# Three-layer GCN then graph attention, each with residual layer norm

A Trainium2 kernel in Tile, and a series of changes to it. Each change is traced through the code, then its result is given.

The kernel handles 64 graphs as 32 pairs, and each 2×2 block product is formed from seven products in `seven`, summed in PSUM banks. For each pair, `front` and `back` compute the three GCN layers and the first layer norm, `gather` multiplies by the adjacency, `attention` forms scores and values from weights streamed through `ring`, and `finish` does the softmax, the second norm and the store. These stages are Python generators, and a string of letters decides the order in which their steps are written, so that neighbouring pairs interleave. `tc.manual_schedule` names PE, DVE, Activation, Pool and SP, so each of them keeps the order of the code. Large SBUF tiles share tags with one or two slots, and a tile's first write waits until the slot's earlier tile has had its last use.

## The reference

~~~python
import numpy as np
import jax
import jax.numpy as jnp
def _softmax(x, axis=-1):
    return jax.nn.softmax(x, axis=axis)
def _gelu(x):
    return jax.nn.gelu(x, approximate=True)
def _silu(x):
    return jax.nn.silu(x)
def _sigmoid(x):
    return jax.nn.sigmoid(x)
def _layernorm(x, axis=-1, eps=1e-5):
    m = jnp.mean(x, axis=axis, keepdims=True)
    v = jnp.var(x, axis=axis, keepdims=True)
    return (x - m) / jnp.sqrt(v + eps)
def _scatter_add(tgt, idx, src, axis=0):
    return tgt.at[idx].add(src)
def _segment_sum(src, seg, n):
    return jax.ops.segment_sum(src, seg, n)
kernel_name = 'mk_adj_resnorm_d2_adj_512_ad221b'
def setup_inputs(seed: int = 0):
    np.random.seed(seed)
    _w = jnp.asarray
    def _rec_inputs():
        import jax
        import jax.numpy as jnp
        _gk = jax.random.key(seed)
        x = -0.0003929 + 0.9999 * jax.random.normal(jax.random.fold_in(_gk, 1), (64, 256, 512), jnp.float32)
        _w = (1.0 + jnp.arange(256, dtype=jnp.float32)) ** -0.5
        _w = _w / _w.mean()
        _pij = jnp.clip(0.125 * _w[:, None] * _w[None, :], 0.0, 1.0)
        _a = jax.random.uniform(jax.random.fold_in(_gk, 2), (64, 256, 256)) < _pij
        _a = jnp.logical_or(_a, jnp.swapaxes(_a, -1, -2))
        _a = jnp.logical_or(_a, jnp.eye(256, dtype=bool))
        _af = _a.astype(jnp.float32)
        _af = _af * jax.random.uniform(jax.random.fold_in(_gk, 3), (64, 256, 256), jnp.float32, 0.05, 1)
        adj = _af
        _nm = jnp.ones((64, 256), dtype=bool)
        nodemask = jnp.where(_nm, 1.0, 0.0).astype(jnp.float32)
        return x, adj, nodemask
    x, adj, nodemask = _rec_inputs()
    def _L0_gnn_setup():
        import jax, jax.numpy as jnp
        import numpy as np
        B, N, F_IN, F_HID, F_OUT = (32, 1024, 512, 512, 512)
        def _gcn_layer(x, adj, W, b):
            support = jnp.einsum('bnf,fh->bnh', x, W)
            return jnp.einsum('bnm,bmh->bnh', adj, support) + b
        key = jax.random.key(seed)
        ks = jax.random.split(key, 8)
        def xavier(k, fan_in, fan_out):
            bound = float(np.sqrt(6.0 / (fan_in + fan_out)))
            return jax.random.uniform(k, (fan_in, fan_out), jnp.float32, -bound, bound)
        return {'batch_graph': jax.random.normal(ks[0], (B, N, F_IN), jnp.float32), 'adj': jax.random.uniform(ks[1], (B, N, N), jnp.float32), 'W1': xavier(ks[2], F_IN, F_HID), 'b1': jnp.zeros((F_HID,), jnp.float32), 'W2': xavier(ks[3], F_HID, F_HID), 'b2': jnp.zeros((F_HID,), jnp.float32), 'W3': xavier(ks[4], F_HID, F_OUT), 'b3': jnp.zeros((F_OUT,), jnp.float32)}
    _L0_gnn_all = _L0_gnn_setup()
    _L0_gnn_in = {k: v for k, v in _L0_gnn_all.items() if k in ('W1', 'b1', 'W2', 'b2', 'W3', 'b3', )}
    del _L0_gnn_all
    def _L1_gnn_setup():
        import jax, jax.numpy as jnp
        import numpy as np
        B, N, IN_DIM, ATT_DIM = (2, 8192, 512, 512)
        key = jax.random.key(seed)
        k1, k2, k3, k4 = jax.random.split(key, 4)
        X = jax.random.normal(k1, (B, N, IN_DIM), dtype=jnp.float32)
        adj = jax.random.uniform(k2, (B, N, N), dtype=jnp.float32)
        mask = jnp.ones((B, N), dtype=jnp.float32)
        Wqk = jax.random.normal(k3, (IN_DIM, 2 * ATT_DIM), dtype=jnp.float32) / np.sqrt(IN_DIM)
        Wv = jax.random.normal(k4, (IN_DIM, IN_DIM), dtype=jnp.float32) / np.sqrt(IN_DIM)
        return {'X': X, 'adj': adj, 'mask': mask, 'Wqk': Wqk, 'Wv': Wv}
    _L1_gnn_all = _L1_gnn_setup()
    _L1_gnn_in = {k: v for k, v in _L1_gnn_all.items() if k in ('Wqk', 'Wv', )}
    del _L1_gnn_all
    return {
        "x": x,
        "adj": adj,
        "nodemask": nodemask,
        "L0_gnn_W1": _L0_gnn_in["W1"],
        "L0_gnn_b1": _L0_gnn_in["b1"],
        "L0_gnn_W2": _L0_gnn_in["W2"],
        "L0_gnn_b2": _L0_gnn_in["b2"],
        "L0_gnn_W3": _L0_gnn_in["W3"],
        "L0_gnn_b3": _L0_gnn_in["b3"],
        "L1_gnn_Wqk": _L1_gnn_in["Wqk"],
        "L1_gnn_Wv": _L1_gnn_in["Wv"],
    }
def reference(x, adj, nodemask, L0_gnn_W1, L0_gnn_b1, L0_gnn_W2, L0_gnn_b2, L0_gnn_W3, L0_gnn_b3, L1_gnn_Wqk, L1_gnn_Wv):
    import jax
    import jax.numpy as jnp
    def _L0_gnn_ref(batch_graph, adj, W1, b1, W2, b2, W3, b3):
        import jax, jax.numpy as jnp
        import numpy as np
        B, N, F_IN, F_HID, F_OUT = (32, 1024, 512, 512, 512)
        def _gcn_layer(x, adj, W, b):
            support = jnp.einsum('bnf,fh->bnh', x, W)
            return jnp.einsum('bnm,bmh->bnh', adj, support) + b
        x = jax.nn.relu(_gcn_layer(batch_graph, adj, W1, b1))
        x = jax.nn.relu(_gcn_layer(x, adj, W2, b2))
        out = _gcn_layer(x, adj, W3, b3)
        return out
    def _L1_gnn_ref(X, adj, mask, Wqk, Wv):
        import jax, jax.numpy as jnp
        import numpy as np
        B, N, IN_DIM, ATT_DIM = (2, 8192, 512, 512)
        qk = X @ Wqk
        q, k = jnp.split(qk, 2, axis=-1)
        v = X @ Wv
        att_dim = q.shape[-1]
        inv_scale = 1.0 / jnp.sqrt(jnp.float32(att_dim))
        k_m = k * mask[:, :, None]
        agg = jnp.einsum('bij,bjd->bid', adj, k_m)
        w = inv_scale * mask * jnp.einsum('bid,bid->bi', q, agg)
        L = jax.nn.softmax(w, axis=1)[:, :, None] * v
        return L
    x = _layernorm(x + _L0_gnn_ref(x, adj, L0_gnn_W1, L0_gnn_b1, L0_gnn_W2, L0_gnn_b2, L0_gnn_W3, L0_gnn_b3), axis=-1)
    x = _layernorm(x + _L1_gnn_ref(x, adj, nodemask, L1_gnn_Wqk, L1_gnn_Wv), axis=-1)
    return x
~~~

## The kernel

This version passes the check below.

~~~python
import math
from contextlib import ExitStack
import concourse.bass as bass
import concourse.tile as tile
from concourse import mybir
from concourse.masks import make_identity
from concourse._compat import with_exitstack
FP = mybir.dt.float32
AF = mybir.ActivationFunctionType
OP = mybir.AluOpType
AX = mybir.AxisListType
P = 128
PAIR = 2
G = PAIR
@with_exitstack
def gcn_then_graph_attention(ctx: ExitStack, tc: tile.TileContext, xT, xN, adjT, mask, W1, b1, W2, b2, W3, b3,
                             WqT, WkT, Wv, out):
    nc = tc.nc
    NPAIR = xT.shape[0]
    N, D = 256, 512
    NH, DC = N // P, D // P
    HD = D // 2
    EPS = 1e-5
    ISCALE = 1.0 / math.sqrt(D)
    KEYS = ("T1", "T2", "T3", "T4")
    const = ctx.enter_context(tc.tile_pool(name="const", bufs=1))
    pool = ctx.enter_context(tc.tile_pool(name="work", bufs=1))
    small = ctx.enter_context(tc.tile_pool(name="small", bufs=2))
    dram = ctx.enter_context(tc.tile_pool(name="dram", bufs=2, space=bass.MemoryType.DRAM))
    psum = ctx.enter_context(tc.tile_pool(name="psum", bufs=8, space=bass.MemoryType.PSUM))
    E = mybir.EngineType
    ctx.enter_context(tc.manual_schedule(engines={E.PE, E.DVE, E.Activation, E.Pool, E.SP}))
    def bank(shape=(P, G, N)):
        return psum.tile(list(shape), FP, name="ps", tag="ps")
    def tmp():
        return pool.tile([P, D], FP, name="tmp", bufs=6)
    def add(o, a, b):
        nc.vector.tensor_tensor(o, a, b, op=OP.add)
    def padd(o, a, b, op=OP.add):
        nc.gpsimd.tensor_tensor(o, a, b, op=op)
    def load_xT(i, between=None):
        t = pool.tile([P, DC, G, N], FP, name="xT", bufs=1)
        src = xT[i].rearrange("p (c g n) -> p c g n", c=DC, g=G)
        if between is None:
            nc.sync.dma_start(t, src)
        else:
            nc.sync.dma_start(t[:, 2:], src[:, 2:])
            between()
            nc.sync.dma_start(t[:, :2], src[:, :2])
        return [t[:, :2], t[:, 2:]]
    def load_adj(i):
        t = pool.tile([P, NH, G, N], FP, name="aT", bufs=2)
        nc.sync.dma_start(t, adjT[i].rearrange("p (k g n) -> p k g n", k=NH, g=G))
        return t
    def load_x(i):
        t = pool.tile([P, G, NH, D], FP, name="x", tag="x", bufs=1)
        nc.sync.dma_start(t, xN[i].rearrange("p (g h f) -> p g h f", g=G, h=NH))
        return t
    def b_steps(B, Ts, eng):
        sub = OP.subtract
        for o, a, b in ((2, B[3], B[1]), (0, B[1], B[0]), (1, B[3], Ts[0]), (3, B[2], Ts[1])):
            eng.tensor_tensor(Ts[o], a, b, op=sub)
            yield
    def b_sums(B, Ts, eng):
        for _ in b_steps(B, Ts, eng):
            pass
    def shaped(shape):
        t = tmp()
        if len(shape) == 2:
            return t
        return t[:, :shape[1] * shape[2]].rearrange("p (a b) -> p a b", a=shape[1])
    def seven(mm, shape, c11, c12, c21, c22, plus=None):
        x = bank(shape)
        mm(1, x, True)
        t1 = shaped(shape)
        nc.scalar.copy(t1, x)
        if plus is not None:
            padd(t1, t1, plus[0])
        yield
        v = bank(shape)
        mm(7, v, True)
        yield
        mm(6, x, False)
        u = shaped(shape)
        nc.scalar.copy(u, x)
        yield
        y = bank(shape)
        mm(2, y, True)
        c11(y, t1)
        yield
        mm(5, x, False)
        q = shaped(shape)
        nc.scalar.copy(q, x)
        if plus is not None:
            padd(q, q, plus[2])
        else:
            c22(v, q)
        yield
        mm(3, x, False)
        if plus is not None:
            c22(v, q)
            padd(u, u, plus[1])
        c12(x)
        yield
        mm(4, v, False)
        c21(v, u)
        yield
    def load_w(w, n):
        q = [tmp().rearrange("p (c f) -> p c f", c=2) if b == 1 else
             const.tile([P, 2, HD], FP, name=f"w{n}_{b}") for b in range(4)]
        ts = [const.tile([P, 2, HD], FP, name=f"w{n}_{s}") for s in KEYS]
        def load(b):
            k, j = 1 - b // 2, b % 2
            nc.sync.dma_start(q[b], w[k * HD:(k + 1) * HD, j * HD:(j + 1) * HD].rearrange("(c p) f -> p c f", p=P))
        def begin():
            for b in (0, 3, 1):
                load(b)
        def end():
            load(2)
            yield from b_steps(q, ts, nc.vector)
            wl[n] = {1: q[0], 2: q[2], 3: q[3], 4: ts[3], 5: ts[0], 6: ts[1], 7: ts[2]}
        return begin, end
    ident = const.tile([P, P], FP, name="ident")
    make_identity(nc, ident)
    def warm(n):
        ps = bank((P, P))
        for _ in range(n):
            nc.tensor.matmul(ps, lhsT=ident, rhs=ident, start=True, stop=True)
    warm(10)
    wl = {}
    begin, end = load_w(W1, 1)
    xTs = load_xT(0, begin)
    for _ in end():
        pass
    aTs = {0: load_adj(0)}
    bcol = []
    for n, b in ((1, b1), (2, b2)):
        t = const.tile([P, DC], FP, name=f"b{n}")
        nc.sync.dma_start(t, b)
        bcol.append(t)
    b3b = const.tile([P, D], FP, name="b3b")
    mask_t = const.tile([P, NH, NPAIR * G], FP, name="mask_t")
    mask_s = const.tile([P, NH, NPAIR * G], FP, name="mask_s")
    eps = const.tile([P, 1], FP, name="eps")
    nc.vector.memset(eps, EPS)
    def prepare():
        for n, w in ((2, W2), (3, W3)):
            begin, end = load_w(w, n)
            begin()
            yield from end()
        aTs[1] = load_adj(1)
        nc.sync.dma_start(b3b, b3.partition_broadcast(P))
        nc.sync.dma_start(mask_t, mask.rearrange("p (h b) -> p h b", h=NH))
        yield
        nc.vector.tensor_scalar(mask_s, mask_t, ISCALE, None, op0=OP.mult)
        yield from make_m()
    OUTER = ((1, 2), (6, 5), (7, 4), (3,))
    INNER = (1, 7, 6, 2, 5, 3, 4)
    STEPS = "ab" * 7 + "cd" * 7
    place = {n: k for k, n in enumerate(n for q in OUTER for n in q)}
    w_dram = [dram.tile([P, 7, len(q), HD], FP, name=f"mv_{k}", bufs=1) for k, q in enumerate(OUTER)]
    uses = []
    for k in STEPS:
        q = "abcd".index(k)
        uses.append((q, sum(u[0] == q for u in uses)))
    RING = 7
    ring = {}
    def fetch(k):
        if k < NPAIR * len(uses):
            q, n = uses[k % len(uses)]
            t = pool.tile([P, 2, HD], FP, name="ring", bufs=RING)
            nc.sync.dma_start(t[:, :len(OUTER[q])], w_dram[q][:, n])
            ring[k] = t
    def make_m():
        wq = pool.tile([P, DC, D], FP, name="wqT", tag="r", bufs=1)
        wk = pool.tile([P, DC, D], FP, name="wkT", tag="T", bufs=1)
        for d in range(DC):
            for t, w in ((wq, WqT), (wk, WkT)):
                nc.sync.dma_start(t[:, d], w[d * P:(d + 1) * P, :])
        m = pool.tile([P, 2, 2, D], FP, name="m", tag="v", bufs=1)
        v = pool.tile([P, 2, 2, D], FP, name="wv", tag="gt", bufs=1)
        nc.sync.dma_start(v, Wv.rearrange("(k c p) f -> p k c f", k=2, p=P))
        yield
        for f in range(DC):
            pt = bank((P, D))
            for d in range(DC):
                for j in range(DC):
                    nc.tensor.matmul(pt[:, j * P:(j + 1) * P], lhsT=wq[:, d, f * P:(f + 1) * P],
                                     rhs=wk[:, d, j * P:(j + 1) * P], start=(d == 0 and j == 0),
                                     stop=(d == DC - 1), skip_group_check=True)
            nc.scalar.copy(m[:, f // 2, f % 2, :], pt)
            yield
        t12 = pool.tile([P, 2, 2, D], FP, name="t12", tag="r", bufs=1)
        t34 = pool.tile([P, 2, 2, D], FP, name="t34", tag="T", bufs=1)
        sub = OP.subtract
        for o, a, b, op in ((t12[:, 0], v[:, 0], m[:, 0], sub), (t12[:, 1], m[:, 1], t12[:, 0], OP.add),
                            (t34[:, 0], m[:, 1], m[:, 0], sub), (t34[:, 1], v[:, 1], t12[:, 1], sub)):
            for c in range(2):
                nc.vector.tensor_tensor(o[:, c], a[:, c], b[:, c], op=op)
                yield
        B = {1: v[:, 0], 2: v[:, 1], 3: m[:, 1], 4: t34[:, 1], 5: t12[:, 0], 6: t12[:, 1], 7: t34[:, 0]}
        at = {n: k for k, n in enumerate(INNER)}
        for q, outer in enumerate(OUTER):
            for k, n in enumerate(outer):
                w = pool.tile([P, 7, HD], FP, name="w7", tag=("Za", "Ia")[place[n] % 2], bufs=1)
                blk = [B[n][:, c, j * HD:(j + 1) * HD] for c in range(2) for j in range(2)]
                for i, b in ((1, blk[0]), (2, blk[2]), (3, blk[3])):
                    nc.scalar.copy(w[:, at[i]], b)
                yield from b_steps(blk, [w[:, at[i]] for i in (5, 6, 7, 4)], nc.vector)
                nc.sync.dma_start(w_dram[q][:, :, k], w)
                yield
        for k in range(RING):
            fetch(k)
    def a_sums(blk, eng=nc.gpsimd):
        S = [pool.tile([P, 2, G, P], FP, name="S", tag="S", bufs=8) for _ in range(4)]
        sub = OP.subtract
        def first():
            eng.tensor_tensor(S[2], blk(0, 0), blk(1, 0), op=sub)
        def rest():
            eng.tensor_tensor(S[0], blk(1, 0), blk(1, 1), op=OP.add)
            eng.tensor_tensor(S[1], S[0], blk(0, 0), op=sub)
        def last():
            eng.tensor_tensor(S[3], blk(0, 1), S[1], op=sub)
        return {1: blk(0, 0), 2: blk(0, 1), 4: blk(1, 1), 5: S[0], 6: S[1], 7: S[2], 3: S[3]}, first, rest, last
    def lower_first(hT):
        return lambda h, k: hT[1 - k][:, :, :, h * P:(h + 1) * P]
    def support(src, w, last=None):
        C = [[pool.tile([P, G, HD], FP, name="sup", tag="sup", bufs=7) for _ in range(2)] for _ in range(2)]
        def mm(n, ps, first):
            for g in range(G):
                for c in range(2):
                    nc.tensor.matmul(ps[:, g], lhsT=src[n][:, c, g], rhs=w[n][:, c],
                                     start=(first and g == 0 and c == 0), stop=(g == G - 1 and c == 1),
                                     skip_group_check=True)
        steps = seven(mm, (P, G, HD), lambda y, t: add(C[0][0], y, t), lambda x: nc.scalar.copy(C[0][1], x),
                      lambda v, t: add(C[1][0], v, t), lambda v, t: add(C[1][1], v, t))
        for _ in range(2):
            next(steps)
            yield
        if last is not None:
            last()
        yield from steps
        return C
    def aggregate(C, aT, b):
        hT = [pool.tile([P, 2, G, N], FP, name="hT", tag="act", bufs=2) for _ in range(2)]
        src, first, rest, last = a_sums(lower_first(hT))
        for c in (2, 3, 0, 1):
            ps = bank()
            for g in range(G):
                for k in range(NH):
                    nc.tensor.matmul(ps[:, g], lhsT=C[k][c // 2][:, g, (c % 2) * P:(c % 2 + 1) * P],
                                     rhs=aT[:, k, g], start=(g == 0 and k == 0), stop=(g == G - 1 and k == NH - 1),
                                     skip_group_check=True)
            nc.scalar.activation(hT[c // 2][:, c % 2], ps, AF.Relu, bias=b[:, c:c + 1])
            if c == 3:
                first()
            if c == 1:
                rest()
            yield
        return src, last
    def adj_sums(aT, put):
        S = pool.tile([P, 4, G, P], FP, name="aS", bufs=1)
        blk = lambda i, k: aT[:, k, :, i * P:(i + 1) * P]
        sub = OP.subtract
        padd(S[:, 0], blk(1, 0), blk(1, 1))
        yield
        padd(S[:, 1], S[:, 0], blk(0, 0), sub)
        yield
        padd(S[:, 2], blk(0, 0), blk(1, 0), sub)
        yield
        padd(S[:, 3], blk(0, 1), S[:, 1], sub)
        put["aS"] = {1: blk(0, 0), 2: blk(0, 1), 4: blk(1, 1), 5: S[:, 0], 6: S[:, 1], 7: S[:, 2], 3: S[:, 3]}
    def t_sums(B):
        T = pool.tile([P, 4, G, HD], FP, name="T", tag="T", bufs=1)
        Ts = [T[:, k] for k in range(4)]
        b_sums((B[0][0], B[0][1], B[1][0], B[1][1]), Ts, nc.gpsimd)
        return Ts
    def adj_times(aS, B, Ts, c11, c12, c21, c22, plus=None):
        mov = {1: B[0][0], 2: B[1][0], 3: B[1][1], 4: Ts[3], 5: Ts[0], 6: Ts[1], 7: Ts[2]}
        def mm(n, ps, first):
            for g in range(G):
                nc.tensor.matmul(ps[:, g], lhsT=aS[n][:, g], rhs=mov[n][:, g], start=(first and g == 0),
                                 stop=(g == G - 1), skip_group_check=True)
        yield from seven(mm, (P, G, HD), c11, c12, c21, c22, plus=plus)
    def inv_std(mvt, n=G):
        sd = small.tile([P, NH, n], FP, name="sd")
        nc.scalar.activation(sd, mvt[:, :, :, 1], AF.Sqrt, bias=eps)
        rs = small.tile([P, NH, n], FP, name="rs")
        nc.vector.reciprocal(rs, sd)
        nb = small.tile([P, NH, n], FP, name="nb")
        nc.vector.scalar_tensor_tensor(nb, mvt[:, :, :, 0], -1.0, rs, op0=OP.mult, op1=OP.mult)
        return rs, nb
    def softmax_rows(w, gs):
        n = len(gs)
        pw = bank((n, N))
        for h in range(NH):
            nc.tensor.transpose(pw[:, h * P:(h + 1) * P], w[:, h, gs[0]:gs[0] + n], ident)
        nmax = small.tile([n, 1], FP, name="nmax")
        nc.vector.tensor_reduce(nmax, pw, AX.X, OP.max, negate=True)
        e = small.tile([n, N], FP, name="e", bufs=1)
        tot = small.tile([n, 1], FP, name="tot")
        nc.scalar.activation(e, pw, AF.Exp, bias=nmax, accum_out=tot)
        rtot = small.tile([n, 1], FP, name="rtot")
        nc.vector.reciprocal(rtot, tot)
        nc.vector.tensor_scalar(e, e, rtot, None, op0=OP.mult)
        return e
    def softmax_cols(sm, gs):
        n = len(gs)
        ps = bank((P, NH, n))
        for h in range(NH):
            nc.tensor.transpose(ps[:, h, :], sm[:, h * P:(h + 1) * P], ident[:n, :n])
        s = small.tile([P, NH, n], FP, name="s", bufs=2)
        nc.vector.tensor_copy(s, ps)
        return s
    def front(i, hT, src, aT, put):
        C = yield from support(src, wl[1])
        if i + 1 < NPAIR:
            put["xT"] = load_xT(i + 1)
        src, last = yield from aggregate(C, aT, bcol[0])
        C = yield from support(src, wl[2], last)
        src, last = yield from aggregate(C, aT, bcol[1])
        put["x"] = load_x(i)
        return (yield from support(src, wl[3], last))
    def sums(i, aT, put):
        fs = [lambda: None] * 3
        if i + 1 < NPAIR:
            put["S"], *fs = a_sums(lower_first(put["xT"]))
        for f in fs:
            f()
            yield
        x = put["x"]
        for g in range(G):
            for h in range(NH):
                padd(x[:, g, h, :], x[:, g, h, :], b3b)
                yield
        yield from adj_sums(aT, put)
    def back(i, C, aS, x, end, put):
        Ts = t_sums(C)
        r = pool.tile([P, G, NH, D], FP, name="r", bufs=1)
        xb = lambda h, j: x[:, :, h, j * HD:(j + 1) * HD]
        rb = lambda h, j: r[:, :, h, j * HD:(j + 1) * HD]
        st = small.tile([P, NH, G, 6], FP, name="st")
        mvt = small.tile([P, NH, G, 2], FP, name="mvt")
        def block(o, a, b, h=None):
            add(o, a, b)
            if h is not None:
                for g in range(G):
                    nc.vector.bn_stats(st[:, h, g], r[:, g, h, :])
                for g in range(G):
                    nc.vector.bn_aggr(mvt[:, h, g], st[:, h, g])
        yield from adj_times(aS, C, Ts, lambda y, t: add(rb(0, 0), y, t), lambda x: block(rb(0, 1), x, xb(0, 1), 0),
                             lambda v, t: block(rb(1, 0), v, t, 1), lambda v, t: add(rb(1, 1), v, t),
                             plus=(xb(0, 0), xb(1, 0), xb(1, 1)))
        rs, nb = inv_std(mvt)
        yield
        b = i * G
        mrs = small.tile([P, NH, G], FP, name="mrs")
        nc.vector.tensor_tensor(mrs, rs, mask_t[:, :, b:b + G], op=OP.mult)
        mnb = small.tile([P, NH, G], FP, name="mnb")
        nc.vector.tensor_tensor(mnb, nb, mask_t[:, :, b:b + G], op=OP.mult)
        xm = pool.tile([P, G, NH, D], FP, name="xm", tag="x", bufs=1)
        def apply(h, g):
            nc.scalar.activation(xm[:, g, h, :], r[:, g, h, :], AF.Identity, scale=mrs[:, h, g:g + 1],
                                 bias=mnb[:, h, g:g + 1])
            nc.vector.tensor_scalar(r[:, g, h, :], r[:, g, h, :], rs[:, h, g:g + 1], nb[:, h, g:g + 1],
                                    op0=OP.mult, op1=OP.add)
        hg = [(h, g) for h in range(NH) for g in range(G)]
        xmb = [[xm[:, :, h, j * HD:(j + 1) * HD] for j in range(2)] for h in range(2)]
        if end:
            warm(20)
            x1T = pool.tile([P, 2, 2, G, N], FP, name="x1T", bufs=1)
            x1b = lambda h, k: x1T[:, k, :, :, h * P:(h + 1) * P]
            for h, g in hg:
                apply(h, g)
            yield
            Ts = t_sums(xmb)
            for h, g in hg:
                yield
                pt = bank((P, 2, 2, P))
                for c in range(DC):
                    nc.tensor.transpose(pt[:, c // 2, c % 2], r[:, g, h, c * P:(c + 1) * P], ident)
                (nc.scalar.copy if h else nc.vector.tensor_copy)(x1T[:, :, :, g, h * P:(h + 1) * P], pt)
        else:
            tr = pool.tile([P, 4, 32, NH, 2, 2, G], FP, name="tr", tag="gt", bufs=1)
            x1T = pool.tile([P, P, NH, 2, 2, G], FP, name="x1T", bufs=1)
            x1b = lambda h, k: x1T[:, :, h, k].rearrange("p n c g -> p c g n")
            for h, g in hg:
                apply(h, g)
                for k in range(2):
                    nc.vector.transpose(tr[:, :, :, h, k, :, g].rearrange("p q j c -> p c q j"),
                                        r[:, g, h, k * HD:(k + 1) * HD].rearrange("p (c q j) -> p c q j", c=2, q=4))
                yield
            via = dram.tile([4, P, D], FP, name="via")
            nc.sync.dma_start(via.rearrange("q p e -> p q e"), tr.rearrange("p q j h k c g -> p q (j h k c g)"))
            for q in range(4):
                nc.sync.dma_start(x1T[q * 32:(q + 1) * 32].rearrange("p (a j) h k c g -> p a (j h k c g)", a=4),
                                  via[q].rearrange("(a i) e -> i a e", a=4))
            yield
            Ts = t_sums(xmb)
        yield
        gt = pool.tile([P, NH, G, D], FP, name="gt", tag="gt", bufs=1)
        gb = lambda h, j: gt[:, h, :, j * HD:(j + 1) * HD]
        def gather():
            steps = adj_times(aS, xmb, Ts, lambda y, t: add(gb(0, 0), y, t), lambda x: nc.scalar.copy(gb(0, 1), x),
                              lambda v, t: add(gb(1, 0), v, t), lambda v, t: add(gb(1, 1), v, t))
            for n, _ in enumerate(steps):
                if n == 6:
                    put["gt"] = gt
                    if i + 2 < NPAIR:
                        aTs[i + 2] = load_adj(i + 2)
                yield
        put["G"] = gather()
        w = small.tile([P, NH, G], FP, name="w", bufs=2)
        put["M"] = attention(i, x1b, w, r, put)
    def attention(i, x1b, w, r, put):
        half = lambda n, s: pool.tile([P, 4 - s, 4, P], FP, name=n, tag=f"{n}{'ab'[s]}", bufs=1)
        Z = [half("Z", s) for s in range(2)]
        I = [pool.tile([P, 4, 4 - s, P], FP, name="I", tag=f"I{'ab'[s]}", bufs=1) for s in range(2)]
        zo = lambda o: Z[o // 4][:, o % 4]
        z = lambda n: zo(place[n]).rearrange("p (c g) n -> p c g n", c=2)
        sub = OP.subtract
        for n, b in ((1, x1b(0, 0)), (2, x1b(0, 1)), (4, x1b(1, 1))):
            nc.scalar.copy(z(n), b)
        for o, a, b, op in ((z(5), x1b(1, 0), x1b(1, 1), OP.add), (z(6), z(5), z(1), sub), (z(7), z(1), x1b(1, 0), sub),
                            (z(3), z(2), z(6), sub)):
            nc.vector.tensor_tensor(o, a, b, op=op)
        yield
        for s in range(2):
            padd(I[s][:, 2], Z[s][:, :, 0], Z[s][:, :, 1], sub)
            padd(I[s][:, 0], Z[s][:, :, 1], Z[s][:, :, 3])
            padd(I[s][:, 1], I[s][:, 0], Z[s][:, :, 0], sub)
            padd(I[s][:, 3], Z[s][:, :, 2], I[s][:, 1], sub)
            yield
        left = {n: (lambda o, k=k: zo(o)[:, k]) for n, k in ((1, 0), (2, 2), (4, 3))}
        left.update({n: (lambda o, k=k: I[o // 4][:, k, o % 4]) for n, k in ((5, 0), (6, 1), (7, 2), (3, 3))})
        at = [i * len(uses)]
        def inner(q, R, more=None):
            outer = OUTER[q]
            def mm(n, ps, first):
                wt = ring.pop(at[0])
                for k, o in enumerate(outer):
                    nc.tensor.matmul(ps[:, k], lhsT=left[n](place[o]), rhs=wt[:, k], start=(first and k == 0),
                                     stop=(k == len(outer) - 1), skip_group_check=True)
                fetch(at[0] + RING)
                at[0] += 1
            if more is None:
                c12, plus = lambda x: nc.scalar.copy(R[:, :, 0, 1], x), None
            else:
                c12 = lambda x: add(R[:, :, 0, 1], x, more[:, :, 0, 1])
                plus = (more[:, :, 0, 0], more[:, :, 1, 0], more[:, :, 1, 1])
            return seven(mm, (P, len(outer), HD), lambda y, t: add(R[:, :, 0, 0], y, t), c12,
                         lambda v, t: add(R[:, :, 1, 0], v, t), lambda v, t: add(R[:, :, 1, 1], v, t), plus=plus)
        v = pool.tile([P, G, NH, D], FP, name="v", tag="v", bufs=1)
        flat = lambda R: R.rearrange("p g j f -> p g (j f)")
        def score(R, h, g):
            t = put["gt"][:, h, g, :]
            b = i * G + g
            nc.vector.scalar_tensor_tensor(t, R[:, g].rearrange("p j f -> p (j f)"), mask_s[:, h, b:b + 1], t,
                                           op0=OP.mult, op1=OP.mult, accum_out=w[:, h, g:g + 1])
        def results(g):
            score(C[:, 0], 1, g)
            yield
            score(B[:, 0], 0, g)
            yield
            add(v[:, g, 1], flat(C[:, 0])[:, g], flat(C[:, 1])[:, g])
            put[g] = r, v, w
            yield
        R = {k: pool.tile([P, 2, G, 2, HD], FP, name="R", tag=t, bufs=1) for k, t in (("a", "T"), ("b", "x1T"))}
        A, B = R["a"], R["b"]
        run = {k: inner("ab".index(k), R[k]) for k in "ab"}
        for n, k in enumerate(STEPS):
            if n == 14:
                add(B[:, 0], B[:, 0], A[:, 0])
                yield
                nc.vector.tensor_tensor(B[:, 0], B[:, 0], B[:, 1], op=sub)
                yield
                add(v[:, :, 0], flat(A[:, 0]), flat(A[:, 1]))
                yield
                C = pool.tile([P, 2, G, 2, HD], FP, name="R", tag="Za", bufs=1)
                run.update(c=inner(2, C, B), d=inner(3, B[:, :1], B[:, :1]))
            if n == 26:
                yield from results(0)
            next(run[k])
            yield
        yield from results(1)
    def finish(i, prev, gs=range(G)):
        r, v, w = prev
        n = len(gs)
        sm = softmax_rows(w, gs)
        yield
        s = softmax_cols(sm, gs)
        for k, g in enumerate(gs):
            for h in range(NH):
                nc.vector.scalar_tensor_tensor(v[:, g, h], v[:, g, h], s[:, h, k:k + 1], r[:, g, h, :],
                                               op0=OP.mult, op1=OP.add)
        yield
        st = small.tile([P, NH, n, 6], FP, name="st")
        mvt = small.tile([P, NH, n, 2], FP, name="mvt")
        for k, g in enumerate(gs):
            for h in range(NH):
                nc.vector.bn_stats(st[:, h, k], v[:, g, h])
                yield
        for k in range(n):
            for h in range(NH):
                nc.vector.bn_aggr(mvt[:, h, k], st[:, h, k])
        rs, nb = inv_std(mvt, n)
        yield
        for k, g in enumerate(gs):
            for h in range(NH):
                nc.scalar.activation(v[:, g, h], v[:, g, h], AF.Identity, scale=rs[:, h, k:k + 1],
                                     bias=nb[:, h, k:k + 1])
                yield
            nc.sync.dma_start(out[i, :, g * NH * D:(g + 1) * NH * D].rearrange("p (h f) -> p h f", h=NH), v[:, g])
    ORDER = ("BFFFEFFEBEFBBBFBFBBFBFEFBFBFBEBBBGFEGSFFEGGFEGEEFEMFMFFFGMMGSMEMMMMMMMMMMMSMMMMMMFSM"
             "FMMFSMMMMFFSMMMSEMMSMFMFSMSMSMM")
    START = ("BFFBBFFFBFBBBBFBBFBBBBBBBFBFBBFFBBBBBBBFFBFBBBFBFBBFBBFBBBFFBFBBBBFBBFFBFBBBBBFSBBBB"
             "SSSBBFSSBSFSBSBSBBBSBSB")
    END = ("BEEBEEBEEBBBBEBBBBEBEEBBBGGEMMBBMGGMEMGMMGMBMMMGMMMMMMMMMMMMMMMMMMMMMMMMXMMMMMXXMMYX"
           "XMMMXMYMMMYYXXYXYXXMYYYXYYY")
    def run(order, **gens):
        res = {}
        for k in order + "FSBGMEXY" * 90:
            if k in gens and k not in res:
                try:
                    next(gens[k])
                except StopIteration as e:
                    res[k] = e.value
        assert len(res) == len(gens)
        return res
    def later(put, f):
        yield from f(put)
    state = prev = None
    xS, *fs = a_sums(lower_first(xTs))
    for f in fs:
        f()
    for i in range(NPAIR + 1):
        gens, put, done = {}, {}, {}
        if i < NPAIR:
            gens["F"] = front(i, xTs, xS, aTs[i], put)
            gens["S"] = sums(i, aTs[i], put)
        if i == 0:
            gens["B"] = prepare()
        else:
            gens["B"] = back(i - 1, *state, i == NPAIR, done)
            for k in "GM":
                gens[k] = later(done, lambda d, k=k: d[k])
        if prev is not None:
            gens["E"] = finish(i - 2, prev)
        if i == NPAIR:
            for g, k in enumerate("XY"):
                gens[k] = later(done, lambda d, g=g: finish(NPAIR - 1, d[g], [g]))
        order = START if i == 0 else ORDER if i < NPAIR else END
        res = run(order.replace(" ", ""), **gens)
        prev = done.get(1)
        if i < NPAIR:
            state = (res["F"], put["aS"], put["x"])
            xTs, xS = put.get("xT"), put.get("S")
def kernel(**inputs):
    import numpy as np
    import concourse.bacc as bacc
    from concourse.bass_utils import run_bass_kernel_spmd
    a = {k: np.asarray(v) for k, v in inputs.items()}
    B, N, D = a["x"].shape
    NP = B // PAIR
    x6 = a["x"].reshape(NP, PAIR, 2, P, D)
    aj = a["adj"].reshape(NP, PAIR, N, 2, P)
    D2 = a["L1_gnn_Wqk"].shape[1] // 2
    col = lambda b: b.reshape(D // P, P).T
    feeds = {
        "xT": a["x"].reshape(NP, PAIR, N, D // P, P).transpose(0, 4, 3, 1, 2).reshape(NP, P, -1),
        "xN": x6.transpose(0, 3, 1, 2, 4).reshape(NP, P, -1),
        "adjT": aj.transpose(0, 4, 3, 1, 2).reshape(NP, P, -1),
        "mask": a["nodemask"].reshape(B, 2, P).transpose(2, 1, 0).reshape(P, -1),
        "W1": a["L0_gnn_W1"], "b1": col(a["L0_gnn_b1"]), "W2": a["L0_gnn_W2"], "b2": col(a["L0_gnn_b2"]),
        "W3": a["L0_gnn_W3"], "b3": a["L0_gnn_b3"],
        "WqT": a["L1_gnn_Wqk"][:, :D2].T, "WkT": a["L1_gnn_Wqk"][:, D2:].T, "Wv": a["L1_gnn_Wv"],
    }
    nc = bacc.Bacc("TRN2", target_bir_lowering=False, num_devices=1)
    arrays, args = {}, []
    for name, v in feeds.items():
        v = np.ascontiguousarray(v)
        arrays[f"in_{name}"] = v
        args.append(nc.dram_tensor(f"in_{name}", v.shape, mybir.dt.from_np(v.dtype), kind="ExternalInput").ap())
    args.append(nc.dram_tensor("out_0", (NP, P, PAIR * 2 * D), FP, kind="ExternalOutput").ap())
    with tile.TileContext(nc) as tc:
        gcn_then_graph_attention(tc, *args)
    r = run_bass_kernel_spmd(nc, [arrays], core_ids=[0])
    o = r.results[0]["out_0"].reshape(NP, P, PAIR, 2, D)
    return np.ascontiguousarray(o.transpose(0, 2, 3, 1, 4).reshape(B, N, D))
~~~

## The check

Each version is built for the chip and then run in the instruction-level simulator with its race detector on. The run must end, and the outputs must be finite and agree with the reference within bounds. A version can fail by a data race (a PSUM bank conflict among them), a semaphore race, a deadlock, NaN or inf, wrong values, a read of memory that it has not written, or a refusal by the build. The simulator fills memory that was never written with NaN and refuses most reads of bytes that still belong to an earlier tile. Tile gives a tile its slot at its first write; tiles of one tag take their slots in the order in which the code first writes them, while other ready work may be reordered; a deadlock over slots is found when the kernel is built.

## Change 1, to the kernel above

~~~diff
--- before.py
+++ after.py
@@ -336,7 +336,7 @@
         yield from adj_sums(aT, put)
     def back(i, C, aS, x, end, put):
         Ts = t_sums(C)
-        r = pool.tile([P, G, NH, D], FP, name="r", bufs=1)
+        r = pool.tile([P, G, NH, D], FP, name="r", tag="xT" if end else "r", bufs=1)
         xb = lambda h, j: x[:, :, h, j * HD:(j + 1) * HD]
         rb = lambda h, j: r[:, :, h, j * HD:(j + 1) * HD]
         st = small.tile([P, NH, G, 6], FP, name="st")
@@ -368,8 +368,8 @@
         xmb = [[xm[:, :, h, j * HD:(j + 1) * HD] for j in range(2)] for h in range(2)]
         if end:
             warm(20)
-            x1T = pool.tile([P, 2, 2, G, N], FP, name="x1T", bufs=1)
-            x1b = lambda h, k: x1T[:, k, :, :, h * P:(h + 1) * P]
+            x1T = [pool.tile([P, 2, G, N], FP, name="x1T", tag="act", bufs=2) for _ in range(2)]
+            x1b = lambda h, k: x1T[k][:, :, :, h * P:(h + 1) * P]
             for h, g in hg:
                 apply(h, g)
             yield
@@ -379,7 +379,8 @@
                 pt = bank((P, 2, 2, P))
                 for c in range(DC):
                     nc.tensor.transpose(pt[:, c // 2, c % 2], r[:, g, h, c * P:(c + 1) * P], ident)
-                (nc.scalar.copy if h else nc.vector.tensor_copy)(x1T[:, :, :, g, h * P:(h + 1) * P], pt)
+                for k in range(2):
+                    (nc.scalar.copy if h else nc.vector.tensor_copy)(x1T[k][:, :, g, h * P:(h + 1) * P], pt[:, k])
         else:
             tr = pool.tile([P, 4, 32, NH, 2, 2, G], FP, name="tr", tag="gt", bufs=1)
             x1T = pool.tile([P, P, NH, 2, 2, G], FP, name="x1T", bufs=1)
@@ -511,21 +512,19 @@
                                      bias=nb[:, h, k:k + 1])
                 yield
             nc.sync.dma_start(out[i, :, g * NH * D:(g + 1) * NH * D].rearrange("p (h f) -> p h f", h=NH), v[:, g])
-    ORDER = ("BFFFEFFEBEFBBBFBFBBFBFEFBFBFBEBBBGFEGSFFEGGFEGEEFEMFMFFFGMMGSMEMMMMMMMMMMMSMMMMMMFSM"
-             "FMMFSMMMMFFSMMMSEMMSMFMFSMSMSMM")
-    START = ("BFFBBFFFBFBBBBFBBFBBBBBBBFBFBBFFBBBBBBBFFBFBBBFBFBBFBBFBBBFFBFBBBBFBBFFBFBBBBBFSBBBB"
-             "SSSBBFSSBSFSBSBSBBBSBSB")
-    END = ("BEEBEEBEEBBBBEBBBBEBEEBBBGGEMMBBMGGMEMGMMGMBMMMGMMMMMMMMMMMMMMMMMMMMMMMMXMMMMMXXMMYX"
-           "XMMMXMYMMMYYXXYXYXXMYYYXYYY")
-    def run(order, **gens):
+    ORDER = "BFFFEFFEBEFBBBFBFBBFBFEFBFBFBEBBBGFEGSFFEGGFEGEEFEMFMFFFGMMGSMEMMMMMMMMMMMSMMMMMMFSMFMMFSMMMMFFSMMMSEMMSMFMFSMSMSMM"
+    START = "BFFBBFFFBFBBBBFBBFBBBBBBBFBFBBFFBBBBBBBFFBFBBBFBFBBFBBFBBBFFBFBBBBFBBFFBFBBBBBFSBBBBSSSBBFSSBSFSBSBSBBBSBSB"
+    LAST = "BFFFEFFEBEFBBBFBFBBFBFEFBFBFBEBBBGFEGSFFEGGFEGEEFEMFMFFFGMMGSMEMMMMMMMMMMMSMMMMMMFSMFMMFSMFFSSESFFSSS"
+    END = "BNBNBBNNBNNBNNBNNBNNNNNNNNNNNNNNEEBBBBBBBBGEGEEMMBBMGEGEMEMGEMMGEMBMMMGEMMMMMMMMMMMMMMMMMMMMMMMMXMMMMMXXMMYXXMMMXMYMMMYYXXYXYXXMYYYXYYY"
+    def run(order, rest, **gens):
         res = {}
-        for k in order + "FSBGMEXY" * 90:
+        for k in order + rest * 90:
             if k in gens and k not in res:
                 try:
                     next(gens[k])
                 except StopIteration as e:
                     res[k] = e.value
-        assert len(res) == len(gens)
+        assert all(k in res for k in rest if k in gens)
         return res
     def later(put, f):
         yield from f(put)
@@ -545,13 +544,17 @@
             for k in "GM":
                 gens[k] = later(done, lambda d, k=k: d[k])
         if prev is not None:
-            gens["E"] = finish(i - 2, prev)
-        if i == NPAIR:
+            gens["E"] = later(prev, lambda d, i=i: finish(i - 2, d[1]))
+        if i < NPAIR - 1:
+            res = run(ORDER if i else START, "FSBGME", **gens)
+        elif i < NPAIR:
+            res = run(LAST, "FSBGE", **gens)
+            rest = gens["M"]
+        else:
             for g, k in enumerate("XY"):
                 gens[k] = later(done, lambda d, g=g: finish(NPAIR - 1, d[g], [g]))
-        order = START if i == 0 else ORDER if i < NPAIR else END
-        res = run(order.replace(" ", ""), **gens)
-        prev = done.get(1)
+            run(END, "NBGMEXY", N=rest, **gens)
+        prev = done if i else None
         if i < NPAIR:
             state = (res["F"], put["aS"], put["x"])
             xTs, xS = put.get("xT"), put.get("S")
~~~

The change gives the last pair's r the xT slot and its x1T two act tiles, and carries the previous pair's attention into END as N, ahead of its finish as E. Two things are to be checked: whether N stores done[1] before E's first step, and whether E's last DMA to out is issued before the last pair's attention first writes the next tile of tag v.

`attention` sets `put[1]` in its 40th step. `LAST` holds 26 M's and `run(LAST, "FSBGE", **gens)` does not drain M, so N needs 14 more steps. `END` writes its 14th N before its first E, so `done[1]` is there when E looks it up.

`finish` over two graphs takes 12 steps: rows, columns, four `bn_stats`, `inv_std`, four activations, and a twelfth that issues the DMA of `v[:, 1]`. `END` holds 11 E's, so the twelfth falls to the appended `"NBGMEXY"` passes. The last pair's `add(v[:, :, 0], flat(A[:, 0]), flat(A[:, 1]))` is M's 20th step, inside `END`, and tag `v` has `bufs=1`.

The add waits for the one slot, which pair 30's v holds until that twelfth-step DMA. `tc.manual_schedule` lists `E.SP`, so SP keeps the code's order. X's eighth step, also inside `END`, has put the DMA of the last pair's `v[:, 0]` ahead of it. That DMA needs the add, and the add needs the DMA queued behind it. The circle is closed.

Verdict: it deadlocks.

Result: the version deadlocked.

~~~text
DeadlockException: Deadlock detected!
Tile v_18620 (needed by I-18723, InstTensorTensor from kernel.py::38) is waiting for a slot of tag 'v' (without tag= or offset=, a tile's tag is its name) of pool 'work' (bufs=1); all of that tag's slots are held by v_18189.
If the tiles on a line above must be live at the same time, raise bufs= for their tag or give some of them another tag.
  line 588, in kernel: with tile.TileContext(nc) as tc:
~~~

## Change 2, to the kernel above

~~~diff
--- before.py
+++ after.py
@@ -336,7 +336,7 @@
         yield from adj_sums(aT, put)
     def back(i, C, aS, x, end, put):
         Ts = t_sums(C)
-        r = pool.tile([P, G, NH, D], FP, name="r", bufs=1)
+        r = pool.tile([P, G, NH, D], FP, name="r", tag="xT" if end else "r", bufs=1)
         xb = lambda h, j: x[:, :, h, j * HD:(j + 1) * HD]
         rb = lambda h, j: r[:, :, h, j * HD:(j + 1) * HD]
         st = small.tile([P, NH, G, 6], FP, name="st")
@@ -368,8 +368,8 @@
         xmb = [[xm[:, :, h, j * HD:(j + 1) * HD] for j in range(2)] for h in range(2)]
         if end:
             warm(20)
-            x1T = pool.tile([P, 2, 2, G, N], FP, name="x1T", bufs=1)
-            x1b = lambda h, k: x1T[:, k, :, :, h * P:(h + 1) * P]
+            x1T = [pool.tile([P, 2, G, N], FP, name="x1T", tag="act", bufs=2) for _ in range(2)]
+            x1b = lambda h, k: x1T[k][:, :, :, h * P:(h + 1) * P]
             for h, g in hg:
                 apply(h, g)
             yield
@@ -379,7 +379,8 @@
                 pt = bank((P, 2, 2, P))
                 for c in range(DC):
                     nc.tensor.transpose(pt[:, c // 2, c % 2], r[:, g, h, c * P:(c + 1) * P], ident)
-                (nc.scalar.copy if h else nc.vector.tensor_copy)(x1T[:, :, :, g, h * P:(h + 1) * P], pt)
+                for k in range(2):
+                    (nc.scalar.copy if h else nc.vector.tensor_copy)(x1T[k][:, :, g, h * P:(h + 1) * P], pt[:, k])
         else:
             tr = pool.tile([P, 4, 32, NH, 2, 2, G], FP, name="tr", tag="gt", bufs=1)
             x1T = pool.tile([P, P, NH, 2, 2, G], FP, name="x1T", bufs=1)
@@ -511,21 +512,19 @@
                                      bias=nb[:, h, k:k + 1])
                 yield
             nc.sync.dma_start(out[i, :, g * NH * D:(g + 1) * NH * D].rearrange("p (h f) -> p h f", h=NH), v[:, g])
-    ORDER = ("BFFFEFFEBEFBBBFBFBBFBFEFBFBFBEBBBGFEGSFFEGGFEGEEFEMFMFFFGMMGSMEMMMMMMMMMMMSMMMMMMFSM"
-             "FMMFSMMMMFFSMMMSEMMSMFMFSMSMSMM")
-    START = ("BFFBBFFFBFBBBBFBBFBBBBBBBFBFBBFFBBBBBBBFFBFBBBFBFBBFBBFBBBFFBFBBBBFBBFFBFBBBBBFSBBBB"
-             "SSSBBFSSBSFSBSBSBBBSBSB")
-    END = ("BEEBEEBEEBBBBEBBBBEBEEBBBGGEMMBBMGGMEMGMMGMBMMMGMMMMMMMMMMMMMMMMMMMMMMMMXMMMMMXXMMYX"
-           "XMMMXMYMMMYYXXYXYXXMYYYXYYY")
-    def run(order, **gens):
+    ORDER = "BFFFEFFEBEFBBBFBFBBFBFEFBFBFBEBBBGFEGSFFEGGFEGEEFEMFMFFFGMMGSMEMMMMMMMMMMMSMMMMMMFSMFMMFSMMMMFFSMMMSEMMSMFMFSMSMSMM"
+    START = "BFFBBFFFBFBBBBFBBFBBBBBBBFBFBBFFBBBBBBBFFBFBBBFBFBBFBBFBBBFFBFBBBBFBBFFBFBBBBBFSBBBBSSSBBFSSBSFSBSBSBBBSBSB"
+    LAST = "BFFFEFFEBEFBBBFBFBBFBFEFBFBFBEBBBGFEGSFFEGGFEGEEFEMFMFFFGMMGSMEMMMMMMMMMMMSMMMMMMFSMFMMFSMFFSSESFFSSS"
+    END = "BNBNBBNNBNNBNNBNNBNNNNNNNNNNNNNNEBEBEBEBEBEBEBEBEEEEEGGEMMBBMGGMEMGMMGMBMMMGMMMMMMMMMMMMMMMMMMMMMMMMXMMMMMXXMMYXXMMMXMYMMMYYXXYXYXXMYYYXYYY"
+    def run(order, rest, **gens):
         res = {}
-        for k in order + "FSBGMEXY" * 90:
+        for k in order + rest * 90:
             if k in gens and k not in res:
                 try:
                     next(gens[k])
                 except StopIteration as e:
                     res[k] = e.value
-        assert len(res) == len(gens)
+        assert all(k in res for k in rest if k in gens)
         return res
     def later(put, f):
         yield from f(put)
@@ -545,13 +544,17 @@
             for k in "GM":
                 gens[k] = later(done, lambda d, k=k: d[k])
         if prev is not None:
-            gens["E"] = finish(i - 2, prev)
-        if i == NPAIR:
+            gens["E"] = later(prev, lambda d, i=i: finish(i - 2, d[1]))
+        if i < NPAIR - 1:
+            res = run(ORDER if i else START, "FSBGME", **gens)
+        elif i < NPAIR:
+            res = run(LAST, "FSBGE", **gens)
+            rest = gens["M"]
+        else:
             for g, k in enumerate("XY"):
                 gens[k] = later(done, lambda d, g=g: finish(NPAIR - 1, d[g], [g]))
-        order = START if i == 0 else ORDER if i < NPAIR else END
-        res = run(order.replace(" ", ""), **gens)
-        prev = done.get(1)
+            run(END, "NBGMEXY", N=rest, **gens)
+        prev = done if i else None
         if i < NPAIR:
             state = (res["F"], put["aS"], put["x"])
             xTs, xS = put.get("xT"), put.get("S")
~~~

The change moves the last pair's r to the xT slot and its x1T to two act tiles, runs the rest of the previous pair's attention in END as N, and interleaves its finish with back. Two things are to be checked: whether N stores done[1] before E's first step, and whether that pair's r and v keep their slots until finish has made its last use of them.

`put[1]` is set in `attention`'s 40th step. `LAST` takes 26 of these steps as M, and `rest = gens["M"]` is the same generator, so N's 14th step stores `done[1]`. `END` writes that N before its first E, and `later` looks up `d[1]` only at E's first `next`. The lookup succeeds.

Pair 30's r sits in the one slot of tag `r`. The last pair's r goes to tag `xT`, whose 8 KiB tile has the same size; its last readers, matmuls in `front(31)`, were drained by `run(LAST, "FSBGE", **gens)`, and `front(31)` loads no further xT. Nothing claims the old r before E's second step reads it. The old v is last used by E's twelfth step, the DMA of `v[:, 1]`, written before `GGEMM`; the next v is first written in M's 20th step. Both slots last long enough.

`x1T` takes the two `act` slots, free since the drained third `support` of `front(31)`, so N's R keeps the `x1T` slot. Each `x1T[k]` is a whole 128-partition tile and matches `pt[:, k]`.

Verdict: it passes the check.

Result: the version passed the check.

## Change 3, on top of change 2

~~~diff
--- before.py
+++ after.py
@@ -336,7 +336,7 @@
         yield from adj_sums(aT, put)
     def back(i, C, aS, x, end, put):
         Ts = t_sums(C)
-        r = pool.tile([P, G, NH, D], FP, name="r", tag="xT" if end else "r", bufs=1)
+        r = pool.tile([P, G, NH, D], FP, name="r", bufs=1)
         xb = lambda h, j: x[:, :, h, j * HD:(j + 1) * HD]
         rb = lambda h, j: r[:, :, h, j * HD:(j + 1) * HD]
         st = small.tile([P, NH, G, 6], FP, name="st")
~~~

The change returns the last pair's r from the xT slot to the single r slot that every other pair uses. Two things are to be checked: whether finish of the previous pair, run as E in END, makes its last read of the old r before back first writes the new one, and whether N stores done[1] early enough for E to do so.

`back`'s fourth step runs `mm(2, y, True)` and then `c11`, here `add(rb(0, 0), y, t)`: the first write of the new r, on DVE. `END` opens with `BNBNBB`, so this is its sixth letter. `finish` reads the old r in its second step, by four `nc.vector.scalar_tensor_tensor` instructions that take `r[:, g, h, :]`, also on DVE. The first E stands after the long run of N's, so these reads are written after the add.

Two N's precede the fourth B. With the 26 M's of `LAST`, 28 steps of `attention` have been traced there, and `put[1]` is set in the 40th. `done[1]` does not exist yet, so E could not have run by then.

Both r tiles now want tag `r` with `bufs=1`, and `tc.manual_schedule` keeps DVE in the code's order. The add waits for the slot, the slot waits for E's four reads, and those reads wait behind the add on DVE. The circle is closed with one slot. Later DVE adds stop too, so the `tmp` tiles that they read are not returned.

Verdict: it deadlocks.

Result: the version deadlocked.

~~~text
DeadlockException: Deadlock detected!
Tile r_18379 (needed by I-18409, InstTensorTensor from kernel.py::38) is waiting for a slot of tag 'r' (without tag= or offset=, a tile's tag is its name) of pool 'work' (bufs=1); all of that tag's slots are held by r_17865.
Tile tmp_18425 (needed by I-18426, InstTensorCopy from kernel.py::93) is waiting for a slot of tag 'tmp' (without tag= or offset=, a tile's tag is its name) of pool 'work' (bufs=6); all of that tag's slots are held by tmp_18329, tmp_18342, tmp_18385, tmp_18404, tmp_18414, tmp_18420.
Tile ring_18462 (needed by I-18463, InstDMACopy from kernel.py::172) is waiting for a slot of tag 'ring' (without tag= or offset=, a tile's tag is its name) of pool 'work' (bufs=7); all of that tag's slots are held by ring_18340, ring_18391, ring_18399, ring_18412, ring_18418, ring_18430, ring_18436.
[cut]
~~~

## Change 4, on top of change 2

~~~diff
--- before.py
+++ after.py
@@ -368,8 +368,8 @@
         xmb = [[xm[:, :, h, j * HD:(j + 1) * HD] for j in range(2)] for h in range(2)]
         if end:
             warm(20)
-            x1T = [pool.tile([P, 2, G, N], FP, name="x1T", tag="act", bufs=2) for _ in range(2)]
-            x1b = lambda h, k: x1T[k][:, :, :, h * P:(h + 1) * P]
+            x1T = pool.tile([P, 2, 2, G, N], FP, name="x1T", bufs=1)
+            x1b = lambda h, k: x1T[:, k, :, :, h * P:(h + 1) * P]
             for h, g in hg:
                 apply(h, g)
             yield
~~~

The change makes x1T in the end branch of back one tile under its own tag again, with x1b indexing it to match, and leaves the two copies from pt as they are. Two things are to be checked: whether x1T[k] in those copies names a half across all 128 partitions, and whether N's R in the x1T slot is finished with before x1T is first written.

`x1T` is again `pool.tile([P, 2, 2, G, N], FP, name="x1T", bufs=1)`, a single tile with partitions in dim 0 and k in dim 1. The copies still write `x1T[k][:, :, g, h * P:(h + 1) * P]`. In the version it starts from, `x1T` is a Python list and `[k]` picks a tile; here `[k]` indexes dim 0 and leaves `[2, 2, G, N]`, which the slice cuts to `[2, 2, 128]`. By the Trainium skill's SBUF page dim 0 gives the partitions: 2. The source `pt[:, k]` is `[128, 2, 128]`. The sides do not match.

N's R under tag `x1T` is B in `attention`, last read by `score(B[:, 0], 0, g)` in `results(1)`, the generator's 39th step and N's 13th. The copies into `x1T` begin in `back`'s 11th step, and `END` writes that B after three E's, behind all of N. This slot order holds.

So the shape decides. When the 11th step is traced for h = 0, g = 0, k = 0, `nc.vector.tensor_copy` is given 2 partitions against 128, and the kernel is not built.

Verdict: the build refuses it.

Result: the version was refused by the build.

~~~text
AssertionError: tensor_copy partition size mismatch: AP[0] has 2 partitions, AP[1] has 128 partitions
  line 589, in kernel: gcn_then_graph_attention(tc, *args)
  line 556, in gcn_then_graph_attention: run(END, "NBGMEXY", N=rest, **gens)
  line 524, in run: next(gens[k])
  line 383, in back: (nc.scalar.copy if h else nc.vector.tensor_copy)(x1T[k][:, :, g, h * P:(h + 1) * P], pt[:, k])
~~~

## Change 5, on top of change 2

~~~diff
--- before.py
+++ after.py
@@ -86,31 +86,28 @@
         yield
         y = bank(shape)
         mm(2, y, True)
+        t7 = shaped(shape)
+        nc.scalar.copy(t7, v)
+        if plus is not None:
+            padd(t7, t7, plus[2])
+            padd(u, u, plus[1])
         c11(y, t1)
         yield
         mm(5, x, False)
-        q = shaped(shape)
-        nc.scalar.copy(q, x)
-        if plus is not None:
-            padd(q, q, plus[2])
-        else:
-            c22(v, q)
-        yield
-        mm(3, x, False)
-        if plus is not None:
-            c22(v, q)
-            padd(u, u, plus[1])
-        c12(x)
+        c22(x, t7)
         yield
         mm(4, v, False)
         c21(v, u)
         yield
-    def load_w(w, n):
+        mm(3, x, False)
+        c12(x)
+        yield
+    def load_w(w, n, lower=False):
         q = [tmp().rearrange("p (c f) -> p c f", c=2) if b == 1 else
              const.tile([P, 2, HD], FP, name=f"w{n}_{b}") for b in range(4)]
         ts = [const.tile([P, 2, HD], FP, name=f"w{n}_{s}") for s in KEYS]
         def load(b):
-            k, j = 1 - b // 2, b % 2
+            k, j = (1 - b // 2 if lower else b // 2), b % 2
             nc.sync.dma_start(q[b], w[k * HD:(k + 1) * HD, j * HD:(j + 1) * HD].rearrange("(c p) f -> p c f", p=P))
         def begin():
             for b in (0, 3, 1):
@@ -222,8 +219,8 @@
         def last():
             eng.tensor_tensor(S[3], blk(0, 1), S[1], op=sub)
         return {1: blk(0, 0), 2: blk(0, 1), 4: blk(1, 1), 5: S[0], 6: S[1], 7: S[2], 3: S[3]}, first, rest, last
-    def lower_first(hT):
-        return lambda h, k: hT[1 - k][:, :, :, h * P:(h + 1) * P]
+    def blocks(hT, lower=False):
+        return lambda h, k: hT[1 - k if lower else k][:, :, :, h * P:(h + 1) * P]
     def support(src, w, last=None):
         C = [[pool.tile([P, G, HD], FP, name="sup", tag="sup", bufs=7) for _ in range(2)] for _ in range(2)]
         def mm(n, ps, first):
@@ -243,8 +240,8 @@
         return C
     def aggregate(C, aT, b):
         hT = [pool.tile([P, 2, G, N], FP, name="hT", tag="act", bufs=2) for _ in range(2)]
-        src, first, rest, last = a_sums(lower_first(hT))
-        for c in (2, 3, 0, 1):
+        src, first, rest, last = a_sums(blocks(hT))
+        for c in range(DC):
             ps = bank()
             for g in range(G):
                 for k in range(NH):
@@ -252,9 +249,9 @@
                                      rhs=aT[:, k, g], start=(g == 0 and k == 0), stop=(g == G - 1 and k == NH - 1),
                                      skip_group_check=True)
             nc.scalar.activation(hT[c // 2][:, c % 2], ps, AF.Relu, bias=b[:, c:c + 1])
+            if c == 1:
+                first()
             if c == 3:
-                first()
-            if c == 1:
                 rest()
             yield
         return src, last
@@ -324,7 +321,7 @@
     def sums(i, aT, put):
         fs = [lambda: None] * 3
         if i + 1 < NPAIR:
-            put["S"], *fs = a_sums(lower_first(put["xT"]))
+            put["S"], *fs = a_sums(blocks(put["xT"], True))
         for f in fs:
             f()
             yield
@@ -480,10 +477,10 @@
                 C = pool.tile([P, 2, G, 2, HD], FP, name="R", tag="Za", bufs=1)
                 run.update(c=inner(2, C, B), d=inner(3, B[:, :1], B[:, :1]))
             if n == 26:
-                yield from results(0)
+                yield from results(1)
             next(run[k])
             yield
-        yield from results(1)
+        yield from results(0)
     def finish(i, prev, gs=range(G)):
         r, v, w = prev
         n = len(gs)
@@ -512,10 +509,14 @@
                                      bias=nb[:, h, k:k + 1])
                 yield
             nc.sync.dma_start(out[i, :, g * NH * D:(g + 1) * NH * D].rearrange("p (h f) -> p h f", h=NH), v[:, g])
-    ORDER = "BFFFEFFEBEFBBBFBFBBFBFEFBFBFBEBBBGFEGSFFEGGFEGEEFEMFMFFFGMMGSMEMMMMMMMMMMMSMMMMMMFSMFMMFSMMMMFFSMMMSEMMSMFMFSMSMSMM"
-    START = "BFFBBFFFBFBBBBFBBFBBBBBBBFBFBBFFBBBBBBBFFBFBBBFBFBBFBBFBBBFFBFBBBBFBBFFBFBBBBBFSBBBBSSSBBFSSBSFSBSBSBBBSBSB"
-    LAST = "BFFFEFFEBEFBBBFBFBBFBFEFBFBFBEBBBGFEGSFFEGGFEGEEFEMFMFFFGMMGSMEMMMMMMMMMMMSMMMMMMFSMFMMFSMFFSSESFFSSS"
-    END = "BNBNBBNNBNNBNNBNNBNNNNNNNNNNNNNNEBEBEBEBEBEBEBEBEEEEEGGEMMBBMGGMEMGMMGMBMMMGMMMMMMMMMMMMMMMMMMMMMMMMXMMMMMXXMMYXXMMMXMYMMMYYXXYXYXXMYYYXYYY"
+    ORDER = ("BFEFFFEBFBEFBBBFBBFBBFFFBFBESBEFBBGFFGEFEEGEGFFEFESFFGMMGSFEMGMMFMMMMMMMMMMMMMMMMMFM"
+             "MMMMMSFMMMSSMMSMSSFMFSMFMMEMSMMFM")
+    START = ("FBBFBFFFBBFBBBFBBFBBBBFBFFBBBBBBFBBFBBBBBBBBFFFFBBFBBBBBBFFBBSBFFBFBBSFBBBFFSBBBFSBB"
+             "BBSBFBSBFBSSSSBSBBBSBBB")
+    LAST = ("BFEFFFEBFBEFBBBFBBFBBFFFBFBESBEFBBGFFGEFEEGEGFFEFESFFGMMGSFEMGMMFMMMMMMMMMMMMMMMMMFM"
+            "MMMMMSFMMMSSMMSMSSFMFSMFMMEMSMMFM")
+    END = ("EEBEBEBEEBBBEEEBBBEEBBBBBBGMGMGBGMMBMEMMMMMGGMMMBMMMMGMMMMMMMMMMMMMMMMMMXMXMMMMXMMYM"
+           "XMXXMXMYMYYYXXYYMMXXMYXYYYY")
     def run(order, rest, **gens):
         res = {}
         for k in order + rest * 90:
@@ -529,7 +530,7 @@
     def later(put, f):
         yield from f(put)
     state = prev = None
-    xS, *fs = a_sums(lower_first(xTs))
+    xS, *fs = a_sums(blocks(xTs, True))
     for f in fs:
         f()
     for i in range(NPAIR + 1):
@@ -544,14 +545,14 @@
             for k in "GM":
                 gens[k] = later(done, lambda d, k=k: d[k])
         if prev is not None:
-            gens["E"] = later(prev, lambda d, i=i: finish(i - 2, d[1]))
+            gens["E"] = later(prev, lambda d, i=i: finish(i - 2, d[0]))
         if i < NPAIR - 1:
             res = run(ORDER if i else START, "FSBGME", **gens)
         elif i < NPAIR:
             res = run(LAST, "FSBGE", **gens)
             rest = gens["M"]
         else:
-            for g, k in enumerate("XY"):
+            for g, k in enumerate("YX"):
                 gens[k] = later(done, lambda d, g=g: finish(NPAIR - 1, d[g], [g]))
             run(END, "NBGMEXY", N=rest, **gens)
         prev = done if i else None
~~~

The change reorders the products in seven, makes lower-half-first order an option of load_w and blocks, swaps the results order, and rewrites the step strings. Two things are to be checked: whether the order of seven's mm calls matches INNER, by which ring's weights are stored and fetched, and whether load_w(W1, 1) lays out W1's halves in the order that blocks(xTs, True) gives x.

`seven` now calls `mm` for products 1, 7, 6, 2, 5, 4, 3. `INNER` is still `(1, 7, 6, 2, 5, 3, 4)`: `make_m` stores each weight at `w[:, at[i]]` by that order, and `inner` takes `ring.pop(at[0])` by call count, whatever `n` is. The sixth call thus multiplies `left[4]` by the weight of product 3, and the seventh `left[3]` by that of product 4. The blocks given by `c21` and `c12` are wrong. `support` and `adj_times` look operands up by `n` and are unaffected.

`load_w(W1, 1)` leaves `lower=False`, so `k` is `b // 2` and `q[0]` holds rows 0 to 255 of W1. `blocks(xTs, True)` gives `hT[1 - k]`, so `blk(h, 0)` is `t[:, 2:]`, features 256 to 511. Product 1 pairs those features with rows 0 to 255, and the first layer contracts swapped halves.

The W1 fault is met first, because a pair's `front` feeds its attention. Every tile read has been written and every wait is met, so the run ends with finite outputs that do not agree with the reference.

Verdict: it gives wrong values.

Result: the version gave wrong values.

~~~text
output 0 (64, 256, 512): relative error 7.301e-01 (under 2e-2 is asked for); farthest at (40, 0, 472): -2.2727880477905273 for 2.3342278003692627
~~~
